# A change to a kernel

A Trainium2 kernel in raw Bass. Each change is traced through the code before it is run; then its result is given, and at the end why.

## The inputs

From the reference program:

~~~python
kernel_name = 'mk_flamingo_gated_d1_seqx_r4_e7b2b3'
~~~

The reference program's inputs, by name, type and shape:

~~~text
x: float32 [16, 256, 256]
ctx_1024: float32 [16, 256, 256]
g_xattn: float32 [1]
g_ffn: float32 [1]
L0_xattn_W_Q: float32 [16, 256, 16]
L0_xattn_W_K: float32 [16, 256, 16]
L0_xattn_W_V: float32 [16, 256, 16]
L0_xattn_g_w: float32 [256, 256]
L0_xattn_g_b: float32 [256]
L0_xattn_out_w: float32 [256, 256]
L0_xattn_out_b: float32 [256]
L0_ffn_Wg: float32 [256, 8]
L0_ffn_Wu: float32 [8, 256, 512]
L0_ffn_Wd: float32 [8, 512, 256]
L0_ffn_W1: float32 [256, 512]
L0_ffn_W2: float32 [512, 256]
~~~

## The kernel

This version passes the check below. Parts that the changes do not touch are left out, as marked.

~~~python
from contextlib import ExitStack
import numpy as np
import concourse.bass as bass
from concourse import mybir
F32, F16 = mybir.dt.float32, mybir.dt.float16
I32, U32 = mybir.dt.int32, mybir.dt.uint32
ALU, ACT, AX = mybir.AluOpType, mybir.ActivationFunctionType, mybir.AxisListType
P = 128
B, L, D, H = 16, 256, 256, 16
HD = D // H
T = B * L // P
KC = D // P
E, F = 8, 512
FC = F // P
CPB = L // P
WS = 256.0
QS = 16.0
LN_EPS = 1e-5
GN_EPS = 1e-5 * (QS * QS) ** 2
CAP = T * P + P
NJ = 2 * T + E
NU = (E + 1) * 4
UP, DOWN = 0, 2 * (E + 1)
UNROLL = 4
class Idx:
    def __init__(self, c, i=None):
        self.c, self.i = c, i
    def at(self, n, k=0):
        v = n * self.c + k
        return v if self.i is None else self.i * (UNROLL * n) + v
    def per(self, m, n, k=0):
        v = n * (self.c // m) + k
        return v if self.i is None else self.i * (UNROLL // m * n) + v
    def slot(self, n):
        return self.c % n
    def __add__(self, k):
        return Idx(self.c + k, self.i)
def tables():
# ... lines 39 to 42 left out
    scale = base[None, :] ** power[:, None]
# ... lines 44 to 65 left out
    before = (np.arange(P)[:, None] < np.arange(P)[None, :])
    e8 = np.arange(E)
    c32 = [cos.reshape(P, -1), sin.reshape(P, -1), smask.reshape(P, -1), tri, np.eye(P),
           np.tile(e8, (P, 1)), np.tile(e8 * CAP, (P, 1)), np.arange(P)[:, None],
# ... lines 70 to 75 left out
NQKVG = 4 * D
WA = dict(qkvg=KC * NQKVG, out=KC * D, gate=KC * E)
def cuts(widths):
    at, out = 0, {}
    for name, n in widths.items():
        out[name] = slice(at, at + n)
        at += n
    return out, at
def build(nc, x_d, ctx_d, wa_d, bias_d, gains_d, wf_d, c32_d, c16_d, out_d):
# ... lines 85 to 90 left out
    by_expert = nc.dram_tensor("rows_by_expert", [E * CAP, D], F32).ap()
    answers = nc.dram_tensor("answers", [NJ * P, D], F32).ap()
    with ExitStack() as ctx:
        def sb(name, shape, dt=F32, c=ctx):
            return c.enter_context(nc.sbuf_tensor(name, shape, dt))
        def ps(name, shape, dt=F32, c=ctx):
            return c.enter_context(nc.psum_tensor(name, shape, dt))
        def sem(name):
            return ctx.enter_context(nc.semaphore(name))
        def wait(eng, s, value):
            if not isinstance(value, int) or value > 0:
                eng.wait_ge(s, value)
        X = sb("X", [P, T, D])
        XT = sb("XT", [P, T, 2, KC, P], F16)
        WFH = sb("WFH", [P, NU, F], F16)
        WFL = sb("WFL", [P, NU, F], F16)
# ... lines 107 to 109 left out
        IDX = sb("IDX", [P, T, 2])
        POS = sb("POS", [P, T, 2])
        GAP = sb("GAP", [P, T])
        seen = sb("seen", [P, 2, E], F16)
        shift = CPB * 4 * D
        def const(name):
            c = cut32[name]
            return c32[:, c.start - shift:c.stop - shift]
        def const16(name):
            return c16[:, cut16[name]]
        with ExitStack() as c1:
            s1 = lambda name, shape, dt=F32: sb(name, shape, dt, c1)
            rot = s1("rot", [P, 2, CPB, 2 * D])
            WAH = s1("WAH", [P, na], F16)
            WAL = s1("WAL", [P, na], F16)
# ... lines 125 to 129 left out
            QKC = s1("QKC", [P, na - KC * NQKVG])
            swp = s1("swp", [P, 2 * D])
            q4 = s1("q4", [P, 2, H, 4, HD], F16)
            QT = s1("QT", [P, H // 2, P], F16)
            KT = s1("KT", [P, H // 2, P], F16)
            sim = s1("sim", [P, H, P])
            V = s1("V", [P, 2, H // 2, 4, HD])
            rT = s1("rT", [P, KC, P])
            sq = s1("sq", [P, D])
            G = s1("G", [P, 2, D])
# ... lines 140 to 142 left out
            VS = s1("VS", [P, 2, D], F16)
# ... lines 144 to 146 left out
            NPW = H + 2
# ... lines 148 to 167 left out
            bVG = ps("bVG", [P, 2 * D], F32, c1)
            bQT = ps("bQT", [P, H // 2, P], F16, c1)
            bS = [ps(f"bS{a}", [P, 4, P], F32, c1) for a in range(2)]
            bR = ps("bR", [P, 2 * D], F32, c1)
            bY = ps("bY", [P, 2 * D], F32, c1)
# ... lines 173 to 187 left out
            rstd = sem("rstd")
            nm1, nm2 = sem("nm1"), sem("nm2")
            xn_done, xn2_done = sem("xn_done"), sem("xn2_done")
# ... lines 191 to 195 left out
            hi4, lo4, dup4 = sem("hi4"), sem("lo4"), sem("dup4")
# ... lines 197 to 202 left out
            pv = sem("pv")
            sq_done, rg_done, y_done = sem("sq_done"), sem("rg_done"), sem("y_done")
            ss_done = sem("ss_done")
            yt, x2t = sem("yt"), sem("x2t")
# ... lines 207 to 212 left out
            rk_done, pos_f = sem("rk_done"), sem("pos_f")
            scat = [sem(f"scat{k}") for k in range(4)]
            w_scaled, w_hi, w_lo = sem("w_scaled"), sem("w_hi"), sem("w_lo")
            FIRST, LAST = -4, 37
            LOOP = (8, 28)
            LN1, XN, PROJ, ROT, SCORE, PV, YY, YT, OUT, XN2, X2T, ROUTE, SCAT = (
                4, 3, 2, 1, 0, -1, -2, -3, -4, -4, -5, -6, -6)
            def steps(eng, step):
                def straight(s):
                    step(lambda k: Idx(s + k) if 0 <= s + k < T else None, s)
                for s in range(FIRST, LOOP[0]):
                    straight(s)
                with eng.Fori(0, (LOOP[1] - LOOP[0]) // UNROLL) as i:
                    for u in range(UNROLL):
                        step(lambda k, u=u: Idx(LOOP[0] + u + k, i), None)
                for s in range(LOOP[1], LAST + 1):
                    straight(s)
            def so_far(stages, tile_of, s):
                if s is not None:
                    return sum(min(max(s + k + 1, 0), T) for k in stages)
                z = [tile_of(k) for k in stages]
                return z[0].i * (UNROLL * len(z)) + sum(k.c + 1 for k in z)
            def heads_of(a):
                return a.rearrange("p (g a e) -> p g a e", a=2, e=HD)
            def unit_of(tile_of, s):
                if s is None:
                    return tile_of(LN1)
                return Idx(s - FIRST) if 0 <= s - FIRST < NU else None
            def stat_step(tile_of, s):
                if s is None:
                    return tile_of(LN1)
                return Idx(s - FIRST) if s - FIRST < T + 8 else None
# ... lines 245 to 272 left out
            def _(pool):
                nc.gpsimd.memset(pexp[:, :], -0.5).then_inc(prep_p, 1)
                nc.gpsimd.memset(pin[:, :, :], 1.0).then_inc(prep_p, 1)
                nc.gpsimd.memset(V[:, :, :, :, :], 0.0).then_inc(prep_p, 1)
                pool.wait_ge(prep_p, 2)
                def step(tile_of, s):
                    t = tile_of(ROT)
                    if t is not None:
                        pool.wait_ge(rots, t.at(1, 1))
                        nc.gpsimd.tensor_tensor(QKC[:, 0:2 * D], QKC[:, 0:2 * D], swp[:, :], ALU.add
                                                ).then_inc(rotated, 1)
                    n = stat_step(tile_of, s)
                    if n is not None and (n.i is not None or n.c >= 1):
                        m = n + -1
                        pool.wait_ge(var_ready, m.at(1, 1))
                        for k, used in ((XN, xn_done), (XN2, xn2_done)):
                            if tile_of(k - 2) is not None:
                                pool.wait_ge(used, tile_of(k - 2).at(1, 1))
                        nc.gpsimd.tensor_tensor(pout[:, m.slot(2), :], pin[:, m.slot(2), :], pexp[:, :],
                                                ALU.pow).then_inc(rstd, 1)
                    c = tile_of(SCAT)
                    if c is not None:
                        pool.wait_ge(pos_done, c.at(1, 1))
                        pool.wait_ge(xn2_done, c.at(1, 1))
                    t = tile_of(YY)
                    if t is not None:
                        pool.wait_ge(rg_done, t.at(1, 1))
                        pool.wait_ge(rstd, n.at(1))
                        nc.gpsimd.tensor_tensor(
                            y[:, t.slot(2), :].rearrange("p (h e) -> p h e", h=H),
                            y[:, t.slot(2), :].rearrange("p (h e) -> p h e", h=H),
                            pout[:, (n + -1).slot(2), 0:H].unsqueeze(2).to_broadcast([P, H, HD]),
                            ALU.mult).then_inc(y_done, 1)
                    t = c
                    if t is not None:
                        for k in range(2):
                            pool.indirect_dma_start(
                                by_expert[:, :], bass.IndirectOffsetOnAxis(ap=posi[:, t.slot(4), k:k + 1], axis=0),
                                xn2[:, t.slot(4), :], None).then_inc(scat[t.slot(4)], 16)
                    t = tile_of(ROT)
                    if t is not None and t.c % 2 == 0:
                        pool.wait_ge(vs_hi, t.per(2, 1, 1))
                        nc.gpsimd.tensor_tensor(heads_of(VS[:, 1, :]), V[:, t.slot(2), :, 0::3, :], heads_of(VS[:, 0, :]), ALU.subtract
                                                ).then_inc(vs_done, 1)
                    u = unit_of(tile_of, s)
                    if u is not None:
                        pool.wait_ge(w_hi, u.at(1, 1))
                        nc.gpsimd.tensor_tensor(WFL[:, bass.ds(u.at(1), 1), :].rearrange("p o n -> p (o n)"),
                                                stage[:, u.slot(2), :],
                                                WFH[:, bass.ds(u.at(1), 1), :].rearrange("p o n -> p (o n)"),
                                                ALU.subtract).then_inc(w_lo, 1)
                steps(pool, step)
                for k in range(4):
                    pool.wait_ge(scat[k], 2 * 16 * (T // 4))
            @block.scalar
            def _(act):
# ... lines 329 to 335 left out
                def step(tile_of, s):
# ... lines 337 to 352 left out
                    if w is not None:
# ... lines 354 to 358 left out
                        for a, at in ((0, q4[:, 0, :, 0::2, :]), (1, q4[:, 1, :, 0:2, :])):
                            nc.scalar.activation(at, r[:, a].unsqueeze(2).to_broadcast([P, H, 2, HD]),
                                                 ACT.Copy).then_inc(hi4, 1)
                    t = tile_of(PV)
                    if t is not None:
                        act.wait_ge(pvt, t.at(1, 1))
                        wait(act, pv, t.at(1))
                        nc.scalar.activation(rT[:, :, :], bRT, ACT.Copy).then_inc(rt_out, 1)
                    if w is not None:
                        act.wait_ge(proj_vg, w.at(1, 1))
                        wait(act, pvt, w.at(1, -1))
                        nc.scalar.activation(V[:, w.slot(2), :, 0::3, :], heads_of(bVG[:, 0:D]), ACT.Copy,
                                             scale=1.0 / WS).then_inc(v_done, 1)
                        if w.c % 2 == 0:
                            act.wait_ge(v_done, w.at(1, 1))
                            wait(act, stated, w.per(2, 1))
                            nc.scalar.activation(heads_of(VS[:, 0, :]), V[:, w.slot(2), :, 0::3, :], ACT.Copy
                                                 ).then_inc(vs_hi, 1)
                    r, t = tile_of(X2T), tile_of(YT)
                    if r is not None:
                        act.wait_ge(x2t, r.at(1, 1))
                    if t is not None:
                        act.wait_ge(yt, t.at(1, 1))
                        wait(act, outp, t.at(1))
                        nc.scalar.activation(ys[:, 0], bY[:, 0:D].rearrange("p (k n) -> p k n", k=KC),
                                             ACT.Copy).then_inc(y_hi, 1)
                    if r is not None:
                        nc.scalar.activation(XT[:, bass.ds(r.at(1), 1), 0].rearrange("p o k n -> p (o k n)"),
                                             bY[:, D:2 * D], ACT.Copy).then_inc(x2_hi, 1)
                    t = tile_of(PV)
                    if t is not None:
                        act.wait_ge(pv, t.at(1, 1))
                        wait(act, ss_done, t.at(1))
                        nc.scalar.activation(sq[:, :], ret, ACT.Square).then_inc(sq_done, 1)
                    if w is not None:
                        wait(act, rg_done, w.at(1, -1))
                        nc.scalar.activation(G[:, w.slot(2), :], bVG[:, D:2 * D], ACT.Silu, scale=1.0 / WS
                                             ).then_inc(g_done, 1)
                    t = tile_of(XN2)
                    if t is not None:
                        act.wait_ge(nm2, t.at(1, 1))
                        wait(act, scat[t.slot(4)], t.per(4, 32))
                        nc.scalar.activation(xn2[:, t.slot(4), :], X[:, bass.ds(t.at(1), 1), :].rearrange("p o d -> p (o d)"),
                                             ACT.Identity, bias=nm[:, 1, t.slot(2):t.slot(2) + 1],
                                             scale=pout[:, (n + -1).slot(2), H:H + 1]).then_inc(xn2_done, 1)
                    t = tile_of(XN)
                    if t is not None:
                        act.wait_ge(nm1, t.at(1, 1))
                        wait(act, t1, t.at(1, -1))
                        nc.scalar.activation(xn[:, t.slot(2), :], X[:, bass.ds(t.at(1), 1), :].rearrange("p o d -> p (o d)"),
                                             ACT.Identity, bias=nm[:, 0, t.slot(2):t.slot(2) + 1],
                                             scale=pout[:, (n + -1).slot(2), H + 1:H + 2]).then_inc(xn_done, 1)
                    u = unit_of(tile_of, s)
                    if u is not None:
# ... lines 413 to 421 left out
            def _(dve):
# ... lines 423 to 425 left out
                for k in range(KC):
                    vec.tensor_reduce(vmean[:, k, :], wv[:, k, 2], AX.X, ALU.add).then_inc(prep_v, 1)
                dve.wait_ge(prep_v, 2)
                for k in range(KC):
# ... lines 430 to 460 left out
                def row(a, t):
                    return a[:, bass.ds(t.at(1), 1), :].rearrange("p o d -> p (o d)")
                def group(a, t):
                    return a[:, bass.ds(t.at(1, -3), 4), :]
                def mask_round(t, r):
                    dve.wait_ge(scored, t.at(2, r + 1))
                    wait(dve, pvt if r else pvh, t.at(1))
                    for a in range(2):
                        vec.tensor_tensor(sim[:, 8 * r + a:8 * r + 8:2, :], bS[a][:, :, :],
                                          const("tri").unsqueeze(1).to_broadcast([P, 4, P]), ALU.mult
                                          ).then_inc(masked, 1)
                def step(tile_of, s):
# ... lines 473 to 498 left out
                    if r is not None:
                        dve.wait_ge(top8, r.at(1, 1))
                        vec.tensor_tensor(gap1[:, r.slot(4):r.slot(4) + 1], m8[:, 1:2], m8[:, 0:1], ALU.subtract
                                          ).then_inc(gap_done, 1)
                        vec.max_index(i8[:, :], m8[:, :], bY[:, D:D + E]).then_inc(top_ix, 1)
                    if m is not None and t is not None:
                        vec.bn_stats(st6[:, 1, :], row(X, t)).then_inc(stats_in, 1)
# ... lines 506 to 508 left out
                    if m is not None and p is not None:
                        dve.wait_ge(ss_done, p.at(1, 1))
                        z = vec.tensor_scalar(pin[:, m.slot(2), 0:H], pin[:, m.slot(2), 0:H], 1.0 / HD, GN_EPS,
                                              ALU.mult, ALU.add)
# ... lines 513 to 524 left out
                    if r is not None:
                        dve.wait_ge(one_done, r.at(1, 1))
                        vec.scalar_tensor_tensor(out=hot[:, :], in0=const("e8"), scalar=ix[:, r.slot(4), 1:2],
                                                 in1=one1[:, :], op0=ALU.is_equal, op1=ALU.add).then_inc(hot_done, 1)
                    if m is not None:
                        if t is not None or q is not None:
                            for k, w_ in ((1, t), (0, q)):
                                if w_ is not None:
                                    vec.bn_aggr(mv[:, k, w_.slot(2), :], st6[:, k, :]).then_inc(aggr, 1)
                            dve.wait_ge(aggr, so_far((LN1 - 1, OUT), tile_of, s))
                            for k, w_ in ((1, t), (0, q)):
                                if w_ is not None:
                                    z = vec.tensor_scalar(pin[:, m.slot(2), H + 1 - k:H + 2 - k],
                                                          mv[:, k, w_.slot(2), 1:2], LN_EPS, None, ALU.add)
                        z.then_inc(var_ready, 1)
                    c = tile_of(SCORE)
                    if c is not None and c.c % 2 == 0:
                        dve.wait_ge(stated, c.per(2, 1, 1))
                        dve.wait_ge(rotated, w.at(1, 1) if w is not None else T)
                        vec.tensor_tensor(Sm, bSt, const("smask"), ALU.mult).then_inc(sm_done, 1)
                        dve.wait_ge(sm_done, c.per(2, 1, 1))
                        wait(dve, qs_done, c.per(2, 1))
                        vec.tensor_copy(S4[:, 0, :], Sm).then_inc(s4_hi, 1)
                        dve.wait_ge(s4_hi, c.per(2, 1, 1))
                        vec.tensor_tensor(S4[:, 1, :], Sm, S4[:, 0, :], ALU.subtract).then_inc(s4_done, 1)
                    if w is not None:
                        dve.wait_ge(hi4, w.at(2, 2))
                        rr = QKC[:, 0:2 * D].rearrange("p (a h e) -> p a h e", a=2, h=H)
                        for a, slot in ((0, 1), (1, 2)):
                            vec.tensor_tensor(q4[:, a, :, slot, :], rr[:, a], q4[:, a, :, 0, :], ALU.subtract
                                              ).then_inc(lo4, 1)
                        for a, slot in ((0, 1), (1, 2)):
                            dve.wait_ge(lo4, w.at(2, a + 1))
                            vec.tensor_copy(q4[:, a, :, 3, :], q4[:, a, :, slot, :]).then_inc(dup4, 1)
                    if c is not None:
                        mask_round(c, 0)
                    if r is not None:
                        dve.wait_ge(ranked, r.at(1, 1))
                        vec.tensor_tensor(rk[:, :], bY[:, D + E:D + 2 * E], const("ebase"), ALU.add
                                          ).then_inc(rk_done, 1)
                        wait(dve, seen_done, r.at(1))
                        vec.tensor_tensor(seen[:, (r + 1).slot(2), :], seen[:, r.slot(2), :], hot[:, :], ALU.add
                                          ).then_inc(seen_done, 1)
                    t = tile_of(PV)
                    if t is not None:
                        dve.wait_ge(pv, t.at(1, 1))
                        dve.wait_ge(sq_done, t.at(1, 1))
                        dve.wait_ge(g_done, t.at(1, 1))
                        wait(dve, yt, t.at(1, -1))
                        vec.tensor_tensor(y[:, t.slot(2), :], ret, G[:, t.slot(2), :], ALU.mult
                                          ).then_inc(rg_done, 1)
                        vec.tensor_reduce(pin[:, n.slot(2), 0:H], sq[:, :].rearrange("p (h e) -> p h e", h=H),
                                          AX.X, ALU.add).then_inc(ss_done, 1)
                    if r is not None:
                        dve.wait_ge(rk_done, r.at(1, 1))
                        for k in range(2):
                            vec.scalar_tensor_tensor(out=junk[:, k, :], in0=const("e8"),
                                                     scalar=ix[:, r.slot(4), k:k + 1], in1=rk[:, :],
                                                     op0=ALU.is_equal, op1=ALU.mult,
                                                     accum_out=pos2[:, r.slot(4), k:k + 1]).then_inc(pos_f, 1)
                    t = tile_of(YT)
                    if t is not None:
                        dve.wait_ge(y_hi, t.at(1, 1))
                        if tile_of(X2T) is not None:
                            dve.wait_ge(x2_hi, tile_of(X2T).at(1, 1))
                        vec.tensor_tensor(ys[:, 1], bY[:, 0:D].rearrange("p (k n) -> p k n", k=KC), ys[:, 0],
                                          ALU.subtract).then_inc(y_lo, 1)
                    t = tile_of(X2T)
                    if t is not None:
# ... lines 594 to 598 left out
                    if r is not None:
                        dve.wait_ge(pos_f, r.at(2, 2))
                        wait(dve, scat[r.slot(4)], r.per(4, 32))
                        vec.tensor_copy(posi[:, r.slot(4), :], pos2[:, r.slot(4), :]).then_inc(pos_done, 1)
                        if r.c % 4 == 3:
                            vec.tensor_copy(group(POS, r), pos2[:, :, :])
                    for k, (off, done, used) in enumerate(((XN, nm1, xn_done), (XN2, nm2, xn2_done))):
                        t = tile_of(off)
                        if t is not None:
                            dve.wait_ge(rstd, n.at(1))
                            wait(dve, used, t.at(1, -1))
                            vec.scalar_tensor_tensor(
                                out=nm[:, k, t.slot(2):t.slot(2) + 1], in0=mv[:, k, t.slot(2), 0:1], scalar=-1.0,
                                in1=pout[:, (n + -1).slot(2), H + 1 - k:H + 2 - k],
                                op0=ALU.mult, op1=ALU.mult).then_inc(done, 1)
                    if c is not None:
                        mask_round(c, 1)
                    t = tile_of(PROJ)
                    if t is not None:
                        dve.wait_ge(proj_qk, t.at(1, 1))
                        wait(dve, hi4, t.at(2))
                        k = t.c % 2
                        vec.tensor_tensor(QKC[:, 0:2 * D], bQK[:, :], rot[:, 0, k, :], ALU.mult
# ... lines 622 to 631 left out
            def _(pe):
                mm = nc.tensor.matmul
                def three(out, parts, first=True, last=True):
                    ops = [(sh, mh) for sh, sl, mh, ml in parts] + \
                          [(sh, ml) for sh, sl, mh, ml in parts] + [(sl, mh) for sh, sl, mh, ml in parts]
                    for k, (st, mo) in enumerate(ops):
                        z = mm(out, st, mo, start=first and k == 0, stop=last and k == len(ops) - 1)
                    return z
                def wa(name, k, a=0, b=None):
                    n = (cuta[name].stop - cuta[name].start) // KC
                    lo = cuta[name].start + k * n
                    b = n if b is None else b
                    return WAH[:, lo + a:lo + b], WAL[:, lo + a:lo + b]
                pe.wait_ge(prep_v, 4)
                pe.wait_ge(dve_chain, 12)
                pe.wait_ge(prep_p, 3)
                def slots_transposed(a, done):
                    src = q4[:, a].rearrange("p (g b) j e -> p g (b j e)", b=2)
                    for g in range(H // 2):
                        z = nc.tensor.transpose(bQT[:, g, :], src[:, g, :], const16("ident"))
                    z.then_inc(done, 1)
                def score_round(t, r):
                    wait(pe, masked, t.at(4, 2 * r))
                    for g in range(4):
                        for a in range(2):
                            q = slice(64 * a, 64 * a + 64)
                            z = mm(bS[a][:, g, :], KT[q, 4 * r + g, :], QT[q, 4 * r + g, :],
                                   start=True, stop=True)
                    z.then_inc(scored, 1)
                def step(tile_of, s):
# ... lines 662 to 667 left out
                            nc.tensor.transpose(bT[:, k, :], xn[:, t.slot(2), P * k:P * k + P], const("ident"))
# ... lines 669 to 684 left out
                    if w is not None:
                        pe.wait_ge(dup4, w.at(2, 2))
                        wait(pe, kt_out, w.at(1))
                        wait(pe, sm_done, (w + 1).per(2, 1))
                        slots_transposed(0, qt)
                    t = tile_of(OUT)
                    if t is not None:
                        pe.wait_ge(y_lo, t.at(1, 1))
                        if tile_of(ROUTE) is not None:
                            pe.wait_ge(x2_lo, tile_of(ROUTE).at(1, 1))
                        three(bY[:, 0:D], [(ys[:, 0, k], ys[:, 1, k], *wa("out", k)) for k in range(KC)], last=False)
                        mm(bY[:, 0:D], const16("ones"), biasw[:, D:2 * D], start=False, stop=True).then_inc(outp, 1)
                    t = tile_of(ROUTE)
                    if t is not None:
# ... lines 699 to 721 left out
                                           VS[:, a, 32 * g:32 * g + 32], start=a == 0, stop=a == 1)
                            z.then_inc(stated, 1)
                        score_round(w, 0)
                    if p is not None:
                        for c in range(KC):
                            pe.wait_ge(masked, p.at(4, 2 + 2 * c))
                            for a in range(2):
                                for k in range(4):
                                    g = 4 * c + k
                                    z = mm(bRT[32 * k:32 * k + 32, c, :],
                                           V[:, p.slot(2), g, 2 * a:2 * a + 2, :].rearrange("p a e -> p (a e)"),
                                           sim[:, 2 * g + a, :], start=p.c % 2 == 0 and c == 0 and a == 0,
                                           stop=c == 1 and a == 1)
                            z.then_inc(pvt if c else pvh, 1)
                    t = tile_of(ROUTE)
                    if t is not None:
                        pe.wait_ge(hot_done, t.at(1, 1))
                        wait(pe, seen_done, t.at(1))
                        mm(bY[:, D + E:D + 2 * E], const16("before"), hot[:, :], start=True, stop=False)
                        mm(bY[:, D + E:D + 2 * E], const16("ones"), seen[:, t.slot(2), :], start=False, stop=True
                           ).then_inc(ranked, 1)
                    t, r = tile_of(YT), tile_of(X2T)
                    if t is not None or r is not None:
                        a = tile_of(OUT)
                        if a is not None:
                            pe.wait_ge(x2_done, a.at(1, 1))
                        a = tile_of(ROUTE)
                        if a is not None:
                            pe.wait_ge(rk_done, a.at(1, 1))
                    if t is not None:
                        pe.wait_ge(y_done, t.at(1, 1))
                        for k in range(KC):
                            z = nc.tensor.transpose(bY[:, P * k:P * k + P], y[:, t.slot(2), P * k:P * k + P],
                                                    const("ident"))
                        z.then_inc(yt, 1)
                    if r is not None:
                        pe.wait_ge(xn2_done, r.at(1, 1))
                        for k in range(KC):
                            z = nc.tensor.transpose(bY[:, D + P * k:D + P * k + P], xn2[:, r.slot(4), P * k:P * k + P],
                                                    const("ident"))
                        z.then_inc(x2t, 1)
                    if p is not None:
                        pe.wait_ge(rt_out, p.at(1, 1))
                        for c in range(KC):
                            z = nc.tensor.transpose(ret[:, P * c:P * c + P], rT[:, c, :], const("ident"))
                        z.then_inc(pv, 1)
                    if w is not None:
                        score_round(w, 1)
                    t = tile_of(PROJ)
                    if t is not None:
                        wait(pe, g_done, t.at(1))
                        three(bVG[:, 0:D], [(xcs[:, 0, KC + k], xcs[:, 1, KC + k], *wa("qkvg", k, 2 * D, 3 * D))
                                            for k in range(KC)])
# ... lines 775 to 779 left out
        NS = 4
        E0, E1 = NS, NS + NJ
        NP = T + NJ
        with ExitStack() as c2:
# ... lines 784 to 823 left out
            LOAD, XTR, UPS, HTR, DNS = 4, 2, 1, 0, -1
            CF = E1 + 1
            STEPS = (-4, CF + T)
            LOOPS = ((8, 72), (E1 + 4, E1 + 24))
            def steps2(eng, step, between=lambda: None):
                def kind(p):
                    return "routed" if E0 <= p < E1 else "shared"
                def straight(s):
                    step(lambda k: (Idx(s + k), kind(s + k)) if 0 <= s + k < NP else (None, None),
                         Idx(s - CF) if 0 <= s - CF < T else None)
# ... lines 834 to 846 left out
            def routed(p):
                return p + -E0
            def shared(p, first):
                return p if first else p + -NJ
            def token_tile(p):
                return shared(p, p.i is None and p.c < E0)
# ... lines 853 to 888 left out
                def place(m):
                    wait(pool, mixed, m.at(1, -3))
                    wait(pool, posg_done, m.at(1))
                    nc.gpsimd.tensor_copy(posg[:, m.slot(4), :],
                                          posk[:, bass.ds(m.at(1), 1), :].rearrange("p o d -> p (o d)")
                                          ).then_inc(posg_done, 1)
                def gather(m):
                    for a in range(2):
                        pool.indirect_dma_start(Y12[:, m.slot(4), a, :], None, answers[:, :],
                                                bass.IndirectOffsetOnAxis(ap=posg[:, m.slot(4), a:a + 1], axis=0)
                                                ).then_inc(y12[m.slot(4)], 16)
# ... lines 900 to 941 left out
                def link(op):
                    n[0] += 1
                    op.then_inc(ch, 1)
                    dve.wait_ge(ch, n[0])
                part = const("part")
                dve.wait_ge(counted, 1)
                vec.scalar_tensor_tensor(out=zrow[:, :], in0=cnt[:, :], scalar=part, in1=const("ebase"),
                                         op0=ALU.add, op1=ALU.add).then_inc(zrows_known, 1)
# ... lines 950 to 956 left out
                link(vec.scalar_tensor_tensor(out=delta[:, :], in0=cs[:, :], scalar=float(P), in1=const("ebase"),
                                              op0=ALU.mult, op1=ALU.subtract))
# ... lines 959 to 986 left out
                def row(a, t):
                    return a[:, bass.ds(t.at(1), 1), :].rearrange("p o d -> p (o d)")
# ... lines 989 to 1021 left out
                def turn():
                    pe.wait_ge(tiles_known, 1)
                    row = xg_t[0:1, :, :].rearrange("p k n -> p (k n)")
                    for k in range(2):
                        z = mm(row[:, k * NJ:k * NJ + NJ], tj[0:NJ, 3 + k:4 + k], const("ident")[0:NJ, 0:NJ],
                               start=True, stop=True)
                    z.then_inc(turned, 1)
                turn()
                def expert(p, kind):
                    if kind == "shared":
                        return 2 * E
                    j = routed(p)
                    e = pe.value_load(ints[0:1, bass.ds(j.at(1, NJ), 1)], min_val=0, max_val=E - 1)
                    return e * 2
                def unit(a, u):
                    return a[:, bass.ds(u, 1), :].rearrange("p o n -> p (o n)")
# ... lines 1038 to 1046 left out
                            z = nc.tensor.transpose(xg_t[:, k, :], xg[:, j.slot(4), P * k:P * k + P], const("ident"))
# ... lines 1048 to 1093 left out
def kernel(x, ctx_1024, g_xattn, g_ffn, L0_xattn_W_Q, L0_xattn_W_K, L0_xattn_W_V, L0_xattn_g_w, L0_xattn_g_b,
# ... lines 1095 to 1097 left out
    def heads(w):
        return np.asarray(w).transpose(1, 0, 2).reshape(D, D)
    def rows(w):
        w = np.asarray(w)
        return w.reshape(KC, P, w.shape[1]).transpose(1, 0, 2).reshape(P, -1)
# ... lines 1103 to 1115 left out
    args = [nc.dram_tensor(n, a.shape, mybir.dt.from_np(a.dtype), kind="ExternalInput").ap()
            for n, a in arrays.items()]
    out = nc.dram_tensor("out", (B, L, D), F32, kind="ExternalOutput").ap()
# ... lines 1119 to 1122 left out
~~~

## The check

Each version is built for the chip and then run in the instruction-level simulator with its race detector on. The run must end, and the outputs must be finite and agree with the reference within bounds. A version can fail by a data race, a semaphore race, a deadlock, NaN or inf, wrong values, a read of memory that it has not written, or a refusal by the build. The simulator fills memory that was never written with NaN and refuses most reads of bytes that still belong to an earlier tile.

## Change 1, to the kernel above

~~~diff
--- before.py
+++ after.py
@@ -290,10 +290,6 @@
                                 pool.wait_ge(used, tile_of(k - 2).at(1, 1))
                         nc.gpsimd.tensor_tensor(pout[:, m.slot(2), :], pin[:, m.slot(2), :], pexp[:, :],
                                                 ALU.pow).then_inc(rstd, 1)
-                    c = tile_of(SCAT)
-                    if c is not None:
-                        pool.wait_ge(pos_done, c.at(1, 1))
-                        pool.wait_ge(xn2_done, c.at(1, 1))
                     t = tile_of(YY)
                     if t is not None:
                         pool.wait_ge(rg_done, t.at(1, 1))
@@ -303,24 +299,32 @@
                             y[:, t.slot(2), :].rearrange("p (h e) -> p h e", h=H),
                             pout[:, (n + -1).slot(2), 0:H].unsqueeze(2).to_broadcast([P, H, HD]),
                             ALU.mult).then_inc(y_done, 1)
-                    t = c
-                    if t is not None:
-                        for k in range(2):
-                            pool.indirect_dma_start(
-                                by_expert[:, :], bass.IndirectOffsetOnAxis(ap=posi[:, t.slot(4), k:k + 1], axis=0),
-                                xn2[:, t.slot(4), :], None).then_inc(scat[t.slot(4)], 16)
                     t = tile_of(ROT)
                     if t is not None and t.c % 2 == 0:
                         pool.wait_ge(vs_hi, t.per(2, 1, 1))
                         nc.gpsimd.tensor_tensor(heads_of(VS[:, 1, :]), V[:, t.slot(2), :, 0::3, :], heads_of(VS[:, 0, :]), ALU.subtract
                                                 ).then_inc(vs_done, 1)
-                    u = unit_of(tile_of, s)
+                    u = unit_of(tile_of, s + -1 if s is not None else None)
                     if u is not None:
+                        u = u if s is not None else u + -1
                         pool.wait_ge(w_hi, u.at(1, 1))
+                        c = tile_of(SCAT)
+                        if c is not None:
+                            pool.wait_ge(pos_done, c.at(1, 1))
+                            pool.wait_ge(xn2_done, c.at(1, 1))
                         nc.gpsimd.tensor_tensor(WFL[:, bass.ds(u.at(1), 1), :].rearrange("p o n -> p (o n)"),
                                                 stage[:, u.slot(2), :],
                                                 WFH[:, bass.ds(u.at(1), 1), :].rearrange("p o n -> p (o n)"),
                                                 ALU.subtract).then_inc(w_lo, 1)
+                    t = tile_of(SCAT)
+                    if t is not None:
+                        if u is None:
+                            pool.wait_ge(pos_done, t.at(1, 1))
+                            pool.wait_ge(xn2_done, t.at(1, 1))
+                        for k in range(2):
+                            pool.indirect_dma_start(
+                                by_expert[:, :], bass.IndirectOffsetOnAxis(ap=posi[:, t.slot(4), k:k + 1], axis=0),
+                                xn2[:, t.slot(4), :], None).then_inc(scat[t.slot(4)], 16)
                 steps(pool, step)
                 for k in range(4):
                     pool.wait_ge(scat[k], 2 * 16 * (T // 4))
@@ -374,6 +378,15 @@
                             wait(act, stated, w.per(2, 1))
                             nc.scalar.activation(heads_of(VS[:, 0, :]), V[:, w.slot(2), :, 0::3, :], ACT.Copy
                                                  ).then_inc(vs_hi, 1)
+                    if w is not None:
+                        wait(act, rg_done, w.at(1, -1))
+                        nc.scalar.activation(G[:, w.slot(2), :], bVG[:, D:2 * D], ACT.Silu, scale=1.0 / WS
+                                             ).then_inc(g_done, 1)
+                    t = tile_of(PV)
+                    if t is not None:
+                        act.wait_ge(rg_done, t.at(1, 1))
+                        wait(act, ss_done, t.at(1))
+                        nc.scalar.activation(sq[:, :], ret, ACT.Square).then_inc(sq_done, 1)
                     r, t = tile_of(X2T), tile_of(YT)
                     if r is not None:
                         act.wait_ge(x2t, r.at(1, 1))
@@ -385,15 +398,6 @@
                     if r is not None:
                         nc.scalar.activation(XT[:, bass.ds(r.at(1), 1), 0].rearrange("p o k n -> p (o k n)"),
                                              bY[:, D:2 * D], ACT.Copy).then_inc(x2_hi, 1)
-                    t = tile_of(PV)
-                    if t is not None:
-                        act.wait_ge(pv, t.at(1, 1))
-                        wait(act, ss_done, t.at(1))
-                        nc.scalar.activation(sq[:, :], ret, ACT.Square).then_inc(sq_done, 1)
-                    if w is not None:
-                        wait(act, rg_done, w.at(1, -1))
-                        nc.scalar.activation(G[:, w.slot(2), :], bVG[:, D:2 * D], ACT.Silu, scale=1.0 / WS
-                                             ).then_inc(g_done, 1)
                     t = tile_of(XN2)
                     if t is not None:
                         act.wait_ge(nm2, t.at(1, 1))
@@ -537,6 +541,13 @@
                                     z = vec.tensor_scalar(pin[:, m.slot(2), H + 1 - k:H + 2 - k],
                                                           mv[:, k, w_.slot(2), 1:2], LN_EPS, None, ALU.add)
                         z.then_inc(var_ready, 1)
+                    if r is not None:
+                        dve.wait_ge(ranked, r.at(1, 1))
+                        vec.tensor_tensor(rk[:, :], bY[:, D + E:D + 2 * E], const("ebase"), ALU.add
+                                          ).then_inc(rk_done, 1)
+                        wait(dve, seen_done, r.at(1))
+                        vec.tensor_tensor(seen[:, (r + 1).slot(2), :], seen[:, r.slot(2), :], hot[:, :], ALU.add
+                                          ).then_inc(seen_done, 1)
                     c = tile_of(SCORE)
                     if c is not None and c.c % 2 == 0:
                         dve.wait_ge(stated, c.per(2, 1, 1))
@@ -547,34 +558,15 @@
                         vec.tensor_copy(S4[:, 0, :], Sm).then_inc(s4_hi, 1)
                         dve.wait_ge(s4_hi, c.per(2, 1, 1))
                         vec.tensor_tensor(S4[:, 1, :], Sm, S4[:, 0, :], ALU.subtract).then_inc(s4_done, 1)
-                    if w is not None:
-                        dve.wait_ge(hi4, w.at(2, 2))
-                        rr = QKC[:, 0:2 * D].rearrange("p (a h e) -> p a h e", a=2, h=H)
-                        for a, slot in ((0, 1), (1, 2)):
-                            vec.tensor_tensor(q4[:, a, :, slot, :], rr[:, a], q4[:, a, :, 0, :], ALU.subtract
-                                              ).then_inc(lo4, 1)
-                        for a, slot in ((0, 1), (1, 2)):
-                            dve.wait_ge(lo4, w.at(2, a + 1))
-                            vec.tensor_copy(q4[:, a, :, 3, :], q4[:, a, :, slot, :]).then_inc(dup4, 1)
                     if c is not None:
                         mask_round(c, 0)
-                    if r is not None:
-                        dve.wait_ge(ranked, r.at(1, 1))
-                        vec.tensor_tensor(rk[:, :], bY[:, D + E:D + 2 * E], const("ebase"), ALU.add
-                                          ).then_inc(rk_done, 1)
-                        wait(dve, seen_done, r.at(1))
-                        vec.tensor_tensor(seen[:, (r + 1).slot(2), :], seen[:, r.slot(2), :], hot[:, :], ALU.add
-                                          ).then_inc(seen_done, 1)
                     t = tile_of(PV)
                     if t is not None:
                         dve.wait_ge(pv, t.at(1, 1))
-                        dve.wait_ge(sq_done, t.at(1, 1))
                         dve.wait_ge(g_done, t.at(1, 1))
                         wait(dve, yt, t.at(1, -1))
                         vec.tensor_tensor(y[:, t.slot(2), :], ret, G[:, t.slot(2), :], ALU.mult
                                           ).then_inc(rg_done, 1)
-                        vec.tensor_reduce(pin[:, n.slot(2), 0:H], sq[:, :].rearrange("p (h e) -> p h e", h=H),
-                                          AX.X, ALU.add).then_inc(ss_done, 1)
                     if r is not None:
                         dve.wait_ge(rk_done, r.at(1, 1))
                         for k in range(2):
@@ -582,6 +574,20 @@
                                                      scalar=ix[:, r.slot(4), k:k + 1], in1=rk[:, :],
                                                      op0=ALU.is_equal, op1=ALU.mult,
                                                      accum_out=pos2[:, r.slot(4), k:k + 1]).then_inc(pos_f, 1)
+                    for k, (off, done, used) in enumerate(((XN, nm1, xn_done), (XN2, nm2, xn2_done))):
+                        t = tile_of(off)
+                        if t is not None:
+                            dve.wait_ge(rstd, n.at(1))
+                            wait(dve, used, t.at(1, -1))
+                            vec.scalar_tensor_tensor(
+                                out=nm[:, k, t.slot(2):t.slot(2) + 1], in0=mv[:, k, t.slot(2), 0:1], scalar=-1.0,
+                                in1=pout[:, (n + -1).slot(2), H + 1 - k:H + 2 - k],
+                                op0=ALU.mult, op1=ALU.mult).then_inc(done, 1)
+                    t = tile_of(PV)
+                    if t is not None:
+                        dve.wait_ge(sq_done, t.at(1, 1))
+                        vec.tensor_reduce(pin[:, n.slot(2), 0:H], sq[:, :].rearrange("p (h e) -> p h e", h=H),
+                                          AX.X, ALU.add).then_inc(ss_done, 1)
                     t = tile_of(YT)
                     if t is not None:
                         dve.wait_ge(y_hi, t.at(1, 1))
@@ -602,17 +608,17 @@
                         vec.tensor_copy(posi[:, r.slot(4), :], pos2[:, r.slot(4), :]).then_inc(pos_done, 1)
                         if r.c % 4 == 3:
                             vec.tensor_copy(group(POS, r), pos2[:, :, :])
-                    for k, (off, done, used) in enumerate(((XN, nm1, xn_done), (XN2, nm2, xn2_done))):
-                        t = tile_of(off)
-                        if t is not None:
-                            dve.wait_ge(rstd, n.at(1))
-                            wait(dve, used, t.at(1, -1))
-                            vec.scalar_tensor_tensor(
-                                out=nm[:, k, t.slot(2):t.slot(2) + 1], in0=mv[:, k, t.slot(2), 0:1], scalar=-1.0,
-                                in1=pout[:, (n + -1).slot(2), H + 1 - k:H + 2 - k],
-                                op0=ALU.mult, op1=ALU.mult).then_inc(done, 1)
                     if c is not None:
                         mask_round(c, 1)
+                    if w is not None:
+                        dve.wait_ge(hi4, w.at(2, 2))
+                        rr = QKC[:, 0:2 * D].rearrange("p (a h e) -> p a h e", a=2, h=H)
+                        for a, slot in ((0, 1), (1, 2)):
+                            vec.tensor_tensor(q4[:, a, :, slot, :], rr[:, a], q4[:, a, :, 0, :], ALU.subtract
+                                              ).then_inc(lo4, 1)
+                        for a, slot in ((0, 1), (1, 2)):
+                            dve.wait_ge(lo4, w.at(2, a + 1))
+                            vec.tensor_copy(q4[:, a, :, 3, :], q4[:, a, :, slot, :]).then_inc(dup4, 1)
                     t = tile_of(PROJ)
                     if t is not None:
                         dve.wait_ge(proj_qk, t.at(1, 1))
@@ -722,6 +728,13 @@
                                            VS[:, a, 32 * g:32 * g + 32], start=a == 0, stop=a == 1)
                             z.then_inc(stated, 1)
                         score_round(w, 0)
+                    t = tile_of(ROUTE)
+                    if t is not None:
+                        pe.wait_ge(hot_done, t.at(1, 1))
+                        wait(pe, seen_done, t.at(1))
+                        mm(bY[:, D + E:D + 2 * E], const16("before"), hot[:, :], start=True, stop=False)
+                        mm(bY[:, D + E:D + 2 * E], const16("ones"), seen[:, t.slot(2), :], start=False, stop=True
+                           ).then_inc(ranked, 1)
                     if p is not None:
                         for c in range(KC):
                             pe.wait_ge(masked, p.at(4, 2 + 2 * c))
@@ -733,13 +746,6 @@
                                            sim[:, 2 * g + a, :], start=p.c % 2 == 0 and c == 0 and a == 0,
                                            stop=c == 1 and a == 1)
                             z.then_inc(pvt if c else pvh, 1)
-                    t = tile_of(ROUTE)
-                    if t is not None:
-                        pe.wait_ge(hot_done, t.at(1, 1))
-                        wait(pe, seen_done, t.at(1))
-                        mm(bY[:, D + E:D + 2 * E], const16("before"), hot[:, :], start=True, stop=False)
-                        mm(bY[:, D + E:D + 2 * E], const16("ones"), seen[:, t.slot(2), :], start=False, stop=True
-                           ).then_inc(ranked, 1)
                     t, r = tile_of(YT), tile_of(X2T)
                     if t is not None or r is not None:
                         a = tile_of(OUT)
@@ -748,12 +754,6 @@
                         a = tile_of(ROUTE)
                         if a is not None:
                             pe.wait_ge(rk_done, a.at(1, 1))
-                    if t is not None:
-                        pe.wait_ge(y_done, t.at(1, 1))
-                        for k in range(KC):
-                            z = nc.tensor.transpose(bY[:, P * k:P * k + P], y[:, t.slot(2), P * k:P * k + P],
-                                                    const("ident"))
-                        z.then_inc(yt, 1)
                     if r is not None:
                         pe.wait_ge(xn2_done, r.at(1, 1))
                         for k in range(KC):
@@ -765,6 +765,12 @@
                         for c in range(KC):
                             z = nc.tensor.transpose(ret[:, P * c:P * c + P], rT[:, c, :], const("ident"))
                         z.then_inc(pv, 1)
+                    if t is not None:
+                        pe.wait_ge(y_done, t.at(1, 1))
+                        for k in range(KC):
+                            z = nc.tensor.transpose(bY[:, P * k:P * k + P], y[:, t.slot(2), P * k:P * k + P],
+                                                    const("ident"))
+                        z.then_inc(yt, 1)
                     if w is not None:
                         score_round(w, 1)
                     t = tile_of(PROJ)
~~~

### Trace

1. The hunks in order.
 - Pool: the `SCAT` waits leave the place before `YY`. The scatter goes to the end of the step. The `WFL` unit lags one step (`w_hi`, `w_lo`, `stage`).
 - ACT: `G` (`bVG`, `g_done`) and the Square (`ret`, `sq`, `sq_done`) move before the `bY` copies. The Square now waits for `rg_done`, not `pv`.
 - DVE: `rk`/`seen` move before `Sm`. The `q4` lo/dup block moves after `mask_round(c, 1)`. `rg` loses its `sq_done` wait. The `nm` block moves up, and the `ss_done` reduce goes after it.
 - PE: the ranked matmuls (`bY`) move before PV. The `YT` transposes move after the `ret` transposes.

2. Unit indices.
 - At s=-4, `unit_of(tile_of, -5)` gives s-FIRST=-1, so None. At s=-3 it gives 0, and at s=7 it gives 10.
 - In the loop `tile_of(LN1)` is Idx(12+u, i), and adding -1 gives 11 at s=8. The last trip, s=27, gives 30.
 - s=28 gives 31 and s=32 gives 35=NU-1. s=33 gives None.
 - All 36 units are made once, with slot parity intact because UNROLL is even. `w_hi >= u+1` orders both `WFH` and the read of `stage`.

3. Does the lag starve `stage`? Unit u uses slot u%2, and the load of u+2 needs `w_lo` of u, now in Pool step u-3. ACT needs that load in step u-2. Pool step u-3 needs `w_hi` of u from ACT step u-4, `vs_hi` from ACT step u-3, and DVE's `pos_done` of the same step, none of which is later than that ACT use. The loader and the ACT unit block are left out, so their exact wait on `w_lo` is not visible.

4. Scatter waits. `SCAT` exists for s=6..37. Up to s=32 `u` is not None and both waits sit before the `WFL` op. From s=33 the `if u is None` branch issues them. Both DMAs of tile t therefore follow `pos_done >= t+1` and `xn2_done >= t+1` on the same queue. `posi` and `xn2` are reused only after `scat[...] >= t.per(4, 32)`, the full count of 32 per tile in the slot.

5. Is `ret` read by two engines at once? Before, the order was pv, Square, then the DVE multiply. Now DVE waits `pv`, multiplies and increments `rg_done`. ACT waits `rg_done >= t+1` and then squares. The Trainium skill's PSUM page makes even two reads of one bank and quadrant a collision; here `rg_done` separates them. `rg_done` implies `pv`, so the data is present.

6. Which `w` does PE use? With w=s+1, `score_round(w, 0)` would wait for `masked >= 4(s+1)`, that is `mask_round(s, 1)`, which waits for `pvt >= s` from later in the same PE step. So PE's `w` is tile s. ACT's and DVE's `w` is tile s+1, as PE's PROJ wait `g_done >= s+2` requires.

7. Can PE overwrite `bR` while the Square of tile s-1 still reads it? `rg_done` no longer implies Square completion.
 - PE in step s+1 waits for `dup4` of tile s+1, now made at the end of DVE step s, after the reduce that waited for `sq_done >= s`.
 - In the tail, s+1=32, `w` is None. `OUT` of tile 28 waits for `y_lo >= 29`, written in DVE step 31 after the reduce of tile 30. PV of tile 31 comes after that.
 - The matmuls for the carried state are partly left out, but any after those waits are covered.

8. `G` slot and `sq`. ACT step s writes G for s+1 after `rg_done >= s`, and tile s-1, the slot's last reader, is then done. DVE's `g_done >= s` for tile s-1 comes from ACT step s-2, so there is no cycle. The Square waits `ss_done >= s-1`, so tile s-2's reduce has read `sq`.

9. Cycle through `yt`? DVE's multiply in step s waits `yt >= s-2`, tile s-3, transposed in PE step s. PE now does X2T, then ret (`rt_out`), then YT.
 - `rt_out` is ACT's `rT`, before `G` and Square.
 - `y_done` of tile s-3 comes from Pool step s-1, which needed `rg_done >= s-2`.
 - `xn2_done` of tile s-5 is ACT step s-1. `rk_done` now comes before `Sm` in DVE.
 Hence ACT's new wait on `rg_done` before its `yt` wait is met without any ACT copy of `bY`. First trip s=1: t=0, `yt` wait is skipped, `g_done >= 1` comes from ACT step -1.

10. `bY` bank. `x2_done` and `rk_done` waits precede both transposes. ACT waits for `x2t` and `yt` before its first read, so the swapped order leaves no PE write during that read. At the tail t is None while r exists, leaving only `x2t`. The ranked matmuls keep `hot_done` and `seen_done`. The PV waits they passed ahead of are `masked` counts up to 4(s-1)+4, from DVE step s-1, and give no protection against DVE step s. `rk` is read after `ranked`. No accumulation group in `bY` is seen open across the moved start=True; PV accumulates in another bank.

11. DVE waits for `ranked` before `Sm` and mask 0. PE before it needs `stated` inputs from earlier steps, `masked >= 4s` from DVE step s-1, and `hot_done`, issued earlier in DVE step s. No dependence on `Sm` of step s appears: `slots_transposed` waits `sm_done >= (s+1)//2`, met by step s-2 or s-1. Lines inside that PE stretch are left out.

12. `q4` move. `mask_round(s, 1)` waits for scores of tile s, which used `dup4` from step s-1. Then lo/dup for s+1 follow, and PROJ overwrites `QKC` for s+2 after `hi4 >= 2(s+2)` and after the `lo4` waits, so the DVE reads are complete.

13. `nm` move. `rstd >= n` comes from Pool step s before YY. Pool's previous step needs only `pos_done` of DVE step s-1. `mv` was completed by the `aggr` wait. The reduce writes `pin[:, n.slot(2)]` while Pool reads slot n-1, and the next step's scale waits for `ss_done`. `pexp` and the LN columns are untouched.

14. Weighing. No fault was found. The riskiest access is the late Square of `ret` against PE's next writes to `bR`; for the PV matmuls it is closed by `dve.wait_ge(sq_done, t.at(1, 1))` ahead of the `dup4` and `y_lo` increments that PE awaits. The remaining risk is a left-out wait on `w_lo` or `rg_done`. The forecast is a pass.

Verdict before the run: it passes the check (chance of passing: 86 in 100).

### Result

The version passed the check.

## Why change 1 passed

A near version failed with a data race:

~~~text
PsumBankConflict: PSUM bank conflict (core 0): DVE READ(bR) and the earlier Activation READ(bR) both use PSUM bank 6, partitions 0-31, and nothing orders them: the earlier instruction is Activation instruction #40 and engine DVE is only synchronized with Activation instructions through #37.
Prior Instruction I-744 : ACT Activation wait:S[pv]>=1 out=[dt.float32@sq_set:[[256, 128], [1, 256]]] in=[dt.float32@bR_set+256:[[512, 128], [1, 256]], 0, 1, 0] func=ActivationFunctionType.Square  update:S[sq_done]++1
[cut]
~~~

From that version to this one (the hunks that bear on the fault; one other is left out):

~~~diff
--- before.py
+++ after.py
@@ -379,13 +379,13 @@
                             nc.scalar.activation(heads_of(VS[:, 0, :]), V[:, w.slot(2), :, 0::3, :], ACT.Copy
                                                  ).then_inc(vs_hi, 1)
-                    t = tile_of(PV)
-                    if t is not None:
-                        act.wait_ge(pv, t.at(1, 1))
-                        wait(act, ss_done, t.at(1))
-                        nc.scalar.activation(sq[:, :], ret, ACT.Square).then_inc(sq_done, 1)
                     if w is not None:
                         wait(act, rg_done, w.at(1, -1))
                         nc.scalar.activation(G[:, w.slot(2), :], bVG[:, D:2 * D], ACT.Silu, scale=1.0 / WS
                                              ).then_inc(g_done, 1)
+                    t = tile_of(PV)
+                    if t is not None:
+                        act.wait_ge(rg_done, t.at(1, 1))
+                        wait(act, ss_done, t.at(1))
+                        nc.scalar.activation(sq[:, :], ret, ACT.Square).then_inc(sq_done, 1)
                     r, t = tile_of(X2T), tile_of(YT)
                     if r is not None:
@@ -561,4 +561,11 @@
                     if c is not None:
                         mask_round(c, 0)
+                    t = tile_of(PV)
+                    if t is not None:
+                        dve.wait_ge(pv, t.at(1, 1))
+                        dve.wait_ge(g_done, t.at(1, 1))
+                        wait(dve, yt, t.at(1, -1))
+                        vec.tensor_tensor(y[:, t.slot(2), :], ret, G[:, t.slot(2), :], ALU.mult
+                                          ).then_inc(rg_done, 1)
                     if r is not None:
                         dve.wait_ge(rk_done, r.at(1, 1))
@@ -568,11 +575,15 @@
                                                      op0=ALU.is_equal, op1=ALU.mult,
                                                      accum_out=pos2[:, r.slot(4), k:k + 1]).then_inc(pos_f, 1)
+                    for k, (off, done, used) in enumerate(((XN, nm1, xn_done), (XN2, nm2, xn2_done))):
+                        t = tile_of(off)
+                        if t is not None:
+                            dve.wait_ge(rstd, n.at(1))
+                            wait(dve, used, t.at(1, -1))
+                            vec.scalar_tensor_tensor(
+                                out=nm[:, k, t.slot(2):t.slot(2) + 1], in0=mv[:, k, t.slot(2), 0:1], scalar=-1.0,
+                                in1=pout[:, (n + -1).slot(2), H + 1 - k:H + 2 - k],
+                                op0=ALU.mult, op1=ALU.mult).then_inc(done, 1)
                     t = tile_of(PV)
                     if t is not None:
-                        dve.wait_ge(pv, t.at(1, 1))
-                        dve.wait_ge(g_done, t.at(1, 1))
-                        wait(dve, yt, t.at(1, -1))
-                        vec.tensor_tensor(y[:, t.slot(2), :], ret, G[:, t.slot(2), :], ALU.mult
-                                          ).then_inc(rg_done, 1)
                         dve.wait_ge(sq_done, t.at(1, 1))
                         vec.tensor_reduce(pin[:, n.slot(2), 0:H], sq[:, :].rearrange("p (h e) -> p h e", h=H),
~~~

The easiest place to break is `ret`, in `bR`, which ACT squares and DVE multiplies. The passing kernel before the change put Square first: DVE held `dve.wait_ge(sq_done, t.at(1, 1))` ahead of the multiply. The change drops that wait there and reverses the order. DVE waits for `pv` and multiplies with `.then_inc(rg_done, 1)`, and ACT squares only after `act.wait_ge(rg_done, t.at(1, 1))`.

The near version had the multiply without `sq_done`, and Square still on `act.wait_ge(pv, t.at(1, 1))`. Both readers were released by the same PE increment. DVE's `g_done` wait did not help, because tile s-1's `G` comes from ACT step s-2, before this Square. The message agrees: Square is Activation #40 with `wait:S[pv]>=1`, DVE is synchronized only through #37, and both read `bR`, bank 6. The DVE instruction is cut off; it is likely the multiply by `G`.

The deciding rule, that two engines' reads of one PSUM bank and quadrant must be ordered, is in the message and in the Trainium skill's PSUM page.

The later Square stays clear of PE's next writes: DVE takes `sq_done` before the `ss_done` increment for which PE waits. The new wait closes no cycle, since `yt` for tile s-3 needs no ACT `bY` copy of the same step.

The trace in hindsight. Step 5 decided it: it names the two reads of `ret` and the `rg_done` wait that the near run shows to be needed. Step 7 soundly covers PE's overwrite by the PV matmuls, not by the carried-state matmuls.

Step 13 is false in "needs only `pos_done` of DVE step s-1": Pool's previous step also waits for `rg_done`, `xn2_done`, `vs_hi` and `w_hi`, among others. Step 9 is false in "without any ACT copy of `bY`": PE's `OUT` before it needs `y_lo` of tile s-4, hence the `y_hi` copy of step s-1; only the same step's copies are not needed. Neither closes a cycle.

Steps 3, 7, 10 and 11 leaned on left-out lines; the pass settles those doubts for the simulator. The chip was not run.

To carry over. When a reorder drops the wait that put one engine's PSUM read before another's, check that a new wait orders the two reads the other way; a shared producer semaphore such as `pv` does not.
